# A change to a kernel

A Trainium2 kernel in Tile for eight cores. Each change is traced through the code before it is run; then its result is given, and at the end why.

## The inputs

The reference program's inputs, by name, type and shape, before any split over the cores:

~~~text
x: bfloat16 [64, 256, 256]
ctx_768: bfloat16 [64, 120, 192]
L0_xattn_Wq: bfloat16 [256, 256]
L0_xattn_Wk: bfloat16 [192, 256]
L0_xattn_Wv: bfloat16 [192, 256]
L0_xattn_Wo: bfloat16 [256, 256]
L0_xattn_bo: bfloat16 [256]
L0_ffn_ln1_g: bfloat16 [256]
L0_ffn_ln1_b: bfloat16 [256]
L0_ffn_w1: bfloat16 [1024, 256]
L0_ffn_b1: bfloat16 [1024]
L0_ffn_ln2_g: bfloat16 [1024]
L0_ffn_ln2_b: bfloat16 [1024]
L0_ffn_w2: bfloat16 [256, 1024]
L0_ffn_b2: bfloat16 [256]
~~~

## The kernel

This version passes the check below.

~~~python
from concourse import mybir
from concourse import bass
from concourse.libnrt import PhysicalAddress, get_dma_mask_from_physical, logical_to_physical_core_id
F32 = mybir.dt.float32
BF = mybir.dt.bfloat16
FH = mybir.dt.float16
ACT = mybir.ActivationFunctionType
OP = mybir.AluOpType
AX = mybir.AxisListType
ENG = mybir.EngineType
NCORES = 8
NG = 4
MAGIC = 1536.0
SCALE = 32.0 ** -0.5
EPS = 1e-5
def input_shard_spec():
    ax = ("core_a", "core_b", "hbm")
    return {"x": (ax, None, None), "ctx_768": (ax, None, None)}
def kernel(tc, ins, outs):
    nc = tc.nc
    V, S, T, G = nc.vector, nc.scalar, nc.tensor, nc.gpsimd
    out = outs[0]
    x, ctx = ins["x"], ins["ctx_768"]
    from contextlib import ExitStack
    with ExitStack() as st:
        cp = st.enter_context(tc.sbuf_pool(name="const", bufs=1))
        wp = st.enter_context(tc.sbuf_pool(name="work", bufs=2))
        pbig = st.enter_context(tc.psum_pool(name="pbig", bufs=2))
        pmid = st.enter_context(tc.psum_pool(name="pmid", bufs=2))
        ptr = st.enter_context(tc.psum_pool(name="ptr", bufs=2))
        recv = cp.tile([128, 8, NG, 1024], BF, name="recv")
        cc = st.enter_context(
            tc.collective(replica_groups=[list(range(NCORES))], shared_outs=[recv[:]], sems=NG)
        )
        pid = nc.sync.partition_id()
        cc.wait_entry_barrier(synchronizes=[recv[:]])
        xt = []
        for g in range(NG):
            t = cp.tile([128, 4, 256], BF, name=f"xt{g}")
            xt.append(t)
        def load_x(g):
            nc.sync.dma_start(
                out=xt[g][:].rearrange("p (b j) d -> p b (j d)", b=2),
                in_=x[2 * g : 2 * g + 2].rearrange("b (p j) d -> p b (j d)", p=128),
            )
        load_x(0)
        ctxs = cp.tile([120, 8, 192], BF, name="ctxs")
        S.dma_start(out=ctxs[:], in_=ctx[:].rearrange("b s d -> s b d"))
        wq = cp.tile([128, 2, 256], BF, name="wq")
        wk = cp.tile([128, 2, 256], BF, name="wk")
        wv = cp.tile([128, 2, 256], BF, name="wv")
        wo = cp.tile([128, 2, 256], BF, name="wo")
        for wt, nm in ((wk, "L0_xattn_Wk"), (wv, "L0_xattn_Wv")):
            S.dma_start(out=wt[:, 0, :], in_=ins[nm][0:128, :])
            S.dma_start(out=wt[0:64, 1, :], in_=ins[nm][128:192, :])
        nc.sync.dma_start(out=wq[:], in_=ins["L0_xattn_Wq"][:].rearrange("(k p) n -> p k n", p=128))
        wst = wp.tile([128, 2, 2048], BF, tag="wst", name="wst", bufs=1)
        w1s = wst[:, 0, :].rearrange("p (c d) -> p c d", c=8)
        w2s = wst[:, 1, :].rearrange("p (j h) -> p j h", j=2)
        load_x(1)
        nc.sync.dma_start(out=w1s, in_=ins["L0_ffn_w1"][:].rearrange("(c p) d -> p c d", p=128))
        nc.sync.dma_start(out=w2s, in_=ins["L0_ffn_w2"][:].rearrange("(j p) h -> p j h", p=128))
        nc.sync.dma_start(out=wo[:], in_=ins["L0_xattn_Wo"][:].rearrange("(k p) n -> p k n", p=128))
        bo_pad = cp.tile([128, 256], BF, name="bo_pad")
        b1_pad = cp.tile([128, 1024], BF, name="b1_pad")
        G.memset(bo_pad[:], 0.0)
        G.memset(b1_pad[:], 0.0)
        nc.sync.dma_start(out=bo_pad[0:1, :], in_=ins["L0_xattn_bo"][None, :])
        load_x(2)
        load_x(3)
        b2bc = cp.tile([128, 256], BF, name="b2bc")
        g1bc = cp.tile([128, 256], BF, name="g1bc")
        b1bc = cp.tile([128, 256], BF, name="b1bc")
        g2bc = cp.tile([128, 1024], BF, name="g2bc")
        be2bc = cp.tile([128, 1024], BF, name="be2bc")
        nc.sync.dma_start(out=b2bc[:], in_=ins["L0_ffn_b2"][None, :].to_broadcast([128, 256]))
        nc.sync.dma_start(out=g1bc[:], in_=ins["L0_ffn_ln1_g"][None, :].to_broadcast([128, 256]))
        nc.sync.dma_start(out=b1bc[:], in_=ins["L0_ffn_ln1_b"][None, :].to_broadcast([128, 256]))
        nc.sync.dma_start(out=g2bc[:], in_=ins["L0_ffn_ln2_g"][None, :].to_broadcast([128, 1024]))
        nc.sync.dma_start(out=be2bc[:], in_=ins["L0_ffn_ln2_b"][None, :].to_broadcast([128, 1024]))
        nc.sync.dma_start(out=b1_pad[0:1, :], in_=ins["L0_ffn_b1"][None, :])
        G.memset(wk[64:128, 1, :], 0.0)
        G.memset(wv[64:128, 1, :], 0.0)
        identb = cp.tile([128, 128], BF, name="identb")
        identh = cp.tile([128, 128], FH, name="identh")
        G.memset(identb[:], 0.0)
        G.affine_select(out=identb[:], in_=identb[:], compare_op=OP.not_equal, fill=1.0, base=0,
                        pattern=[[-1, 128]], channel_multiplier=1)
        V.tensor_copy(identh[:], identb[:])
        onesf = cp.tile([128, 128], F32, name="onesf")
        V.memset(onesf[:], 1.0)
        e0 = cp.tile([128, 128], BF, name="e0")
        G.memset(e0[:], 0.0)
        G.memset(e0[0:1, :], 1.0)
        mhalf = cp.tile([128, 4], F32, name="mhalf")
        G.memset(mhalf[:], -0.5)
        vaug = cp.tile([120, 8, 8, 33], BF, name="vaug")
        G.memset(vaug[:, :, :, 32:33], 1.0)
        ctxT = cp.tile([128, 2, 960], BF, name="ctxT")
        G.memset(ctxT[64:128, 1, :], 0.0)
        for k, w in ((0, 128), (1, 64)):
            ps = ptr.tile([128, 8, 128], BF, tag="tr", name="ps_ctxT")
            for b in range(8):
                T.transpose(ps[0:w, b, 0:120], ctxs[:, b, k * 128 : k * 128 + w], identb[0:120, 0:120])
            V.tensor_copy(ctxT[0:w, k, :].rearrange("p (b s) -> p b s", b=8), ps[0:w, :, 0:120])
        KT = cp.tile([128, 2, 960], BF, name="KT")
        for m in range(2):
            for hf in range(2):
                ps = pmid.tile([128, 512], F32, tag="mid", name="ps_K")
                for k in range(2):
                    T.matmul(ps[:, 0:480], wk[:, k, m * 128 : (m + 1) * 128],
                             ctxT[:, k, hf * 480 : (hf + 1) * 480], start=(k == 0), stop=(k == 1))
                S.copy(KT[:, m, hf * 480 : (hf + 1) * 480], ps[:, 0:480])
        for b2 in range(4):
            ps = pmid.tile([128, 512], F32, tag="mid", name="ps_V")
            for bb in range(2):
                b = 2 * b2 + bb
                for k in range(2):
                    T.matmul(ps[0:120, bb * 256 : (bb + 1) * 256], ctxT[:, k, b * 120 : (b + 1) * 120],
                             wv[:, k, :], start=(k == 0), stop=(k == 1))
            V.tensor_copy(vaug[:, 2 * b2 : 2 * b2 + 2, :, 0:32],
                          ps[0:120, :].rearrange("p (b h d) -> p b h d", b=2, h=8))
        recs = cp.tile([128, 16, 8], F32, name="recs")
        x1 = cp.tile([128, 16, 256], F32, name="x1")
        def ln_stats(src4, vscale, veps, tag):
            st_ = wp.tile([128, 4, 6], F32, tag=tag + "st", name="st_")
            mv = wp.tile([128, 4, 2], F32, tag=tag + "mv", name="mv")
            for t in range(4):
                V.bn_stats(st_[:, t, :], src4[:, t, :])
            for t in range(4):
                V.bn_aggr(mv[:, t, :], st_[:, t, :])
            ve = wp.tile([128, 4], F32, tag=tag + "ve", name="ve")
            V.tensor_scalar(ve[:], mv[:, :, 1], vscale, veps, op0=OP.mult, op1=OP.add)
            r = wp.tile([128, 4], F32, tag=tag + "r", name="r")
            G.tensor_tensor(r[:], ve[:], mhalf[:], op=OP.pow)
            nmr = wp.tile([128, 4], F32, tag=tag + "nmr", name="nmr")
            V.scalar_tensor_tensor(nmr[:], mv[:, :, 0], -1.0, r[:], op0=OP.mult, op1=OP.mult)
            return r, nmr
        stt_ = {}
        def attn1(g):
            r, nmr = ln_stats(xt[g], 1.0, EPS, "a")
            xh = wp.tile([128, 4, 256], BF, tag="xh", name="xh")
            for t in range(4):
                G.tensor_scalar(xh[:, t, :], xt[g][:, t, :], r[:, t : t + 1], nmr[:, t : t + 1],
                                op0=OP.mult, op1=OP.add)
            ps = ptr.tile([128, 2, 512], BF, tag="tr", name="ps_xT")
            for k in range(2):
                for t in range(4):
                    T.transpose(ps[:, k, t * 128 : (t + 1) * 128], xh[:, t, k * 128 : (k + 1) * 128], identb[:])
            xT = wp.tile([128, 2, 512], BF, tag="xT", name="xT")
            V.tensor_copy(xT[:], ps[:])
            qT = wp.tile([128, 2, 512], BF, tag="qT", name="qT")
            for m in range(2):
                pq = pmid.tile([128, 512], F32, tag="mid", name="pq")
                for k in range(2):
                    T.matmul(pq[:], wq[:, k, m * 128 : (m + 1) * 128], xT[:, k, :], start=(k == 0), stop=(k == 1))
                S.copy(qT[:, m, :], pq[:])
            stt_[g] = [qT]
        def attn2(g):
            qT = stt_[g][0]
            pts = []
            stt_[g].append(pts)
            for m in range(2):
                for i in range(2):
                    sc = pbig.tile([128, 2, 512], F32, tag="big", name="sc")
                    for b in range(2):
                        for hh in range(2):
                            r0 = 32 * (2 * i + hh)
                            T.matmul(sc[0:120, hh, b * 256 : (b + 1) * 256],
                                     KT[r0 : r0 + 32, m, (2 * g + b) * 120 : (2 * g + b + 1) * 120],
                                     qT[r0 : r0 + 32, m, b * 256 : (b + 1) * 256], start=True, stop=True)
                    pt = wp.tile([120, 2, 512], BF, tag="pt", name="pt", bufs=6)
                    S.activation(pt[:], sc[0:120], ACT.Exp, scale=SCALE)
                    pts.append(pt)
        def attn3(g):
            pts = stt_[g][1]
            at = wp.tile([128, 4, 256], BF, tag="at", name="at")
            for t in range(4):
                pv = ptr.tile([128, 512], F32, tag="tr", name="pv")
                for h in range(8):
                    T.matmul(pv[:, h * 33 : (h + 1) * 33], pts[h // 2][:, h % 2, t * 128 : (t + 1) * 128],
                             vaug[:, 2 * g + t // 2, h, :], start=True, stop=True)
                pvv = pv[:, 0:264].rearrange("p (h e) -> p h e", h=8)
                rec = recs[:, 4 * g + t, :]
                V.reciprocal(rec, pvv[:, :, 32])
                V.tensor_tensor(at[:, t, :].rearrange("p (h e) -> p h e", h=8), pvv[:, :, 0:32],
                                rec.unsqueeze(2).to_broadcast([128, 8, 32]), op=OP.mult)
            ps = ptr.tile([128, 2, 512], BF, tag="tr", name="ps_aT")
            for k in range(2):
                for t in range(4):
                    T.transpose(ps[:, k, t * 128 : (t + 1) * 128], at[:, t, k * 128 : (k + 1) * 128], identb[:])
            aT = wp.tile([128, 2, 512], BF, tag="aT", name="aT")
            S.copy(aT[:], ps[:])
            for tt in range(2):
                po = pmid.tile([128, 512], F32, tag="mid", name="po")
                for j in range(2):
                    t = 2 * tt + j
                    o = po[:, j * 256 : (j + 1) * 256]
                    for k in range(2):
                        T.matmul(o, aT[:, k, t * 128 : (t + 1) * 128], wo[:, k, :], start=(k == 0), stop=False)
                    T.matmul(o, e0[:], bo_pad[:], start=False, stop=True)
                V.tensor_tensor(x1[:, 4 * g + 2 * tt : 4 * g + 2 * tt + 2, :],
                                po[:].rearrange("p (j d) -> p j d", j=2), xt[g][:, 2 * tt : 2 * tt + 2, :], op=OP.add)
            G.tensor_tensor(xt[g][:], x1[:, 4 * g : 4 * g + 4, :], b2bc[:].unsqueeze(1).to_broadcast([128, 4, 256]),
                            op=OP.add)
        w1T = cp.tile([128, 2, 1024], FH, name="w1T")
        w2T = cp.tile([128, 8, 256], BF, name="w2T")
        g2s = cp.tile([128, 1024], BF, name="g2s")
        swv = cp.tile([128, 4], F32, name="swv")
        def ffn_weights():
            wsum = wp.tile([128, 2], F32, tag="wsum", name="wsum")
            tq = wp.tile([128, 2, 2048], FH, tag="tq", name="tq", bufs=1)
            for wi in range(2):
                S.activation(tq[:, wi, :], wst[:, wi, :], ACT.Abs, accum_out=wsum[:, wi : wi + 1])
            ps = ptr.tile([128, 512], F32, tag="tr", name="ps_ws")
            T.matmul(ps[:, 0:2], onesf[:], wsum[:], start=True, stop=True)
            V.tensor_scalar(swv[:, 0:2], ps[:, 0:2], 1.0 / 262144.0, 1e-5, op0=OP.mult, op1=OP.max)
            V.reciprocal(swv[:, 2:4], swv[:, 0:2])
            for wi in range(2):
                V.tensor_scalar(tq[:, wi, :], wst[:, wi, :], swv[:, 2 + wi : 3 + wi], MAGIC, op0=OP.mult, op1=OP.add)
                V.tensor_scalar(tq[:, wi, :], tq[:, wi, :], MAGIC + 1.0, MAGIC - 1.0, op0=OP.min, op1=OP.max)
                if wi == 0:
                    t3 = tq[:, 0, :].rearrange("p (c d) -> p c d", c=8)
                    for k in range(2):
                        ps = ptr.tile([128, 1024], FH, tag="tr", name="ps_w1")
                        for c in range(8):
                            T.transpose(ps[:, c * 128 : (c + 1) * 128], t3[:, c, k * 128 : (k + 1) * 128], identh[:])
                        V.tensor_scalar(w1T[:, k, :], ps[:], -MAGIC, None, op0=OP.add)
                else:
                    t3 = tq[:, 1, :].rearrange("p (j h) -> p j h", j=2)
                    for q in range(2):
                        ps = ptr.tile([128, 4, 256], FH, tag="tr", name="ps_w2")
                        for c in range(4):
                            for j in range(2):
                                T.transpose(ps[:, c, j * 128 : (j + 1) * 128],
                                            t3[:, j, (4 * q + c) * 128 : (4 * q + c + 1) * 128], identh[:])
                        V.tensor_scalar(w2T[:, 4 * q : 4 * q + 4, :], ps[:], -MAGIC, None, op0=OP.add)
            G.tensor_scalar(g2s[:], g2bc[:], 32.0, 0.0, op0=OP.mult, op1=OP.add)
        fs = {}
        def ffn0(g):
            xg = x1[:, 4 * g : 4 * g + 4, :]
            r, nmr = ln_stats(xg, 1.0 + EPS, EPS * EPS, "f")
            z = wp.tile([128, 4, 256], FH, tag="xh", name="z")
            for t in range(4):
                G.tensor_scalar(z[:, t, :], xg[:, t, :], r[:, t : t + 1], nmr[:, t : t + 1], op0=OP.mult, op1=OP.add)
            G.tensor_tensor(z[:], z[:], g1bc[:].unsqueeze(1).to_broadcast([128, 4, 256]), op=OP.mult)
            h = wp.tile([128, 4, 256], FH, tag="at", name="h")
            V.tensor_tensor(h[:], z[:], b1bc[:].unsqueeze(1).to_broadcast([128, 4, 256]), op=OP.add)
            am = wp.tile([128, 4], F32, tag="am", name="am")
            V.tensor_reduce(am[:], h[:], axis=AX.X, op=OP.max, apply_absolute_value=True)
            a1 = wp.tile([128, 4], F32, tag="a1", name="a1")
            V.tensor_scalar(a1[:], am[:], EPS, 1.0 / 127.0, op0=OP.max, op1=OP.mult)
            s1 = wp.tile([128, 4], F32, tag="s1", name="s1")
            V.reciprocal(s1[:], a1[:])
            a1w = wp.tile([128, 4], F32, tag="a1w", name="a1w")
            V.tensor_scalar(a1w[:], a1[:], swv[:, 0:1], None, op0=OP.mult)
            for t in range(4):
                V.tensor_scalar(h[:, t, :], h[:, t, :], s1[:, t : t + 1], MAGIC, op0=OP.mult, op1=OP.add)
                V.tensor_scalar(h[:, t, :], h[:, t, :], -MAGIC, a1w[:, t : t + 1], op0=OP.add, op1=OP.mult)
            ps = ptr.tile([128, 2, 512], FH, tag="tr", name="ps_hT")
            for k in range(2):
                for t in range(4):
                    T.transpose(ps[:, k, t * 128 : (t + 1) * 128], h[:, t, k * 128 : (k + 1) * 128], identh[:])
            hT = wp.tile([128, 2, 512], FH, tag="aT", name="hT")
            S.copy(hT[:], ps[:])
            fs[("hT", g)] = hT
        def ffn1(i):
            hT = fs[("hT", i // 4)]
            t = i % 4
            pu = pbig.tile([128, 1024], F32, tag="big", name="pu")
            for hf in range(2):
                o = pu[:, hf * 512 : (hf + 1) * 512]
                for k in range(2):
                    T.matmul(o, hT[:, k, t * 128 : (t + 1) * 128], w1T[:, k, hf * 512 : (hf + 1) * 512],
                             start=(k == 0), stop=False)
                T.matmul(o, e0[:], b1_pad[:, hf * 512 : (hf + 1) * 512], start=False, stop=True)
            u = wp.tile([128, 1024], FH, tag="u", name="u", bufs=3)
            su = wp.tile([128, 8], F32, tag="su", name="su", bufs=6)
            S.activation(u[:], pu[:], ACT.Gelu, accum_out=su[:, 0:1])
            junk = wp.tile([128, 1024], FH, tag="junk", name="junk", bufs=1)
            S.activation(junk[:], u[:], ACT.Square, accum_out=su[:, 1:2])
            fs[("u", i)] = (u, su)
        def ffn2(i):
            u, su = fs[("u", i)]
            V.tensor_scalar(su[:, 2:3], su[:, 0:1], -1.0 / 1024.0, None, op0=OP.mult)
            V.scalar_tensor_tensor(su[:, 3:4], su[:, 2:3], su[:, 0:1], su[:, 1:2], op0=OP.mult, op1=OP.add)
            V.tensor_scalar(su[:, 3:4], su[:, 3:4], 0.0, 1024.0 * EPS, op0=OP.max, op1=OP.add)
            G.tensor_tensor(su[:, 4:5], su[:, 3:4], mhalf[:, 0:1], op=OP.pow)
            V.tensor_scalar(u[:], u[:], su[:, 2:3], su[:, 4:5], op0=OP.add, op1=OP.mult)
            hg = wp.tile([128, 1024], FH, tag="hg", name="hg", bufs=3)
            G.tensor_tensor(hg[:], u[:], g2s[:], op=OP.mult)
            V.tensor_tensor(hg[:], hg[:], be2bc[:], op=OP.add)
            fs[("hg", i)] = hg
        def ffn3(i):
            hg = fs[("hg", i)]
            am2 = wp.tile([128, 4], F32, tag="am2", name="am2", bufs=6)
            V.tensor_reduce(am2[:, 0:1], hg[:], axis=AX.X, op=OP.max, apply_absolute_value=True)
            V.tensor_scalar(am2[:, 1:2], am2[:, 0:1], EPS, 1.0 / 127.0, op0=OP.max, op1=OP.mult)
            V.reciprocal(am2[:, 2:3], am2[:, 1:2])
            V.tensor_tensor(am2[:, 3:4], am2[:, 1:2], swv[:, 1:2], op=OP.mult)
            if i % 4:
                S.activation(hg[:], hg[:], ACT.Copy, scale=am2[:, 2:3], bias=MAGIC)
            else:
                V.tensor_scalar(hg[:], hg[:], am2[:, 2:3], MAGIC, op0=OP.mult, op1=OP.add)
            fs[("am", i)] = am2
        def ffn4(i):
            hg, am2 = fs[("hg", i)], fs[("am", i)]
            ps = ptr.tile([128, 1024], FH, tag="tr", name="ps_q2")
            for c in range(8):
                T.transpose(ps[:, c * 128 : (c + 1) * 128], hg[:, c * 128 : (c + 1) * 128], identh[:])
            q2T = wp.tile([128, 8, 128], BF, tag="q2T", name="q2T")
            S.activation(q2T[:].rearrange("p c d -> p (c d)"), ps[:], ACT.Copy, bias=-MAGIC)
            py = pmid.tile([128, 512], F32, tag="mid", name="py")
            for c in range(8):
                T.matmul(py[:, 0:256], q2T[:, c, :], w2T[:, c, :], start=(c == 0), stop=(c == 7))
            ot = xt[i // 4][:, i % 4, :]
            V.scalar_tensor_tensor(ot, py[:, 0:256], am2[:, 3:4], ot, op0=OP.mult, op1=OP.add)
        oview = out[:].rearrange("(r b) (p j) d -> p r b (j d)", r=8, p=128)
        def send(g):
            cc.remote_dma_broadcast_einops(recv[:, :, g, :], xt[g][:].rearrange("p t d -> p (t d)"),
                                           remote_sem=cc.sems[g], repeat="R p f -> S p R f")
        def store(g):
            cc.wait_inc(cc.sems[g], 16, acquire=[recv[:, :, g, :]])
            for b in range(2):
                nc.sync.dma_start(out=oview[:, :, 2 * g + b, :], in_=recv[:, :, g, b * 512 : (b + 1) * 512],
                                  cond=(pid == 0))
        attn1(0)
        for g in range(NG):
            if g + 1 < NG:
                attn1(g + 1)
            attn2(g)
            if g == 0:
                ffn_weights()
            if g > 0:
                attn3(g - 1)
        ffn0(0)
        attn3(NG - 1)
        for sstep in range(16 + 3):
            if sstep - 3 >= 0:
                ffn4(sstep - 3)
                if (sstep - 3) % 4 == 3:
                    send((sstep - 3) // 4)
            if 0 <= sstep - 2 < 16:
                ffn3(sstep - 2)
            if 0 <= sstep - 1 < 16:
                ffn2(sstep - 1)
            if sstep < 16:
                if sstep % 4 == 1 and sstep // 4 + 1 < NG:
                    ffn0(sstep // 4 + 1)
                ffn1(sstep)
            if sstep >= 10 and (sstep - 10) % 4 == 0:
                store((sstep - 10) // 4)
        store(NG - 1)
~~~

## The check

Each version is built for the chip and then run in the instruction-level simulator with its race detector on. The run must end, and the outputs must be finite and agree with the reference within bounds. A version can fail by a data race, a semaphore race, a deadlock, NaN or inf, wrong values, a read of memory that it has not written, or a refusal by the build. The simulator fills memory that was never written with NaN and refuses most reads of bytes that still belong to an earlier tile. Tile gives a tile its slot at its first write; tiles of one tag take their slots in the order in which the code first writes them, while other ready work may be reordered; a deadlock over slots is found when the kernel is built.

## Change 1, to the kernel above

~~~diff
--- before.py
+++ after.py
@@ -237,13 +237,18 @@
                         V.tensor_scalar(w2T[:, 4 * q : 4 * q + 4, :], ps[:], -MAGIC, None, op0=OP.add)
             G.tensor_scalar(g2s[:], g2bc[:], 32.0, 0.0, op0=OP.mult, op1=OP.add)
         fs = {}
-        def ffn0(g):
+        def ffn0a(g):
             xg = x1[:, 4 * g : 4 * g + 4, :]
             r, nmr = ln_stats(xg, 1.0 + EPS, EPS * EPS, "f")
             z = wp.tile([128, 4, 256], FH, tag="xh", name="z")
             for t in range(4):
                 G.tensor_scalar(z[:, t, :], xg[:, t, :], r[:, t : t + 1], nmr[:, t : t + 1], op0=OP.mult, op1=OP.add)
+            fs[("z", g)] = z
+        def ffn0b(g):
+            z = fs[("z", g)]
             G.tensor_tensor(z[:], z[:], g1bc[:].unsqueeze(1).to_broadcast([128, 4, 256]), op=OP.mult)
+        def ffn0c(g):
+            z = fs[("z", g)]
             h = wp.tile([128, 4, 256], FH, tag="at", name="h")
             V.tensor_tensor(h[:], z[:], b1bc[:].unsqueeze(1).to_broadcast([128, 4, 256]), op=OP.add)
             am = wp.tile([128, 4], F32, tag="am", name="am")
@@ -254,6 +259,9 @@
             V.reciprocal(s1[:], a1[:])
             a1w = wp.tile([128, 4], F32, tag="a1w", name="a1w")
             V.tensor_scalar(a1w[:], a1[:], swv[:, 0:1], None, op0=OP.mult)
+            fs[("h", g)] = (h, s1, a1w)
+        def ffn0d(g):
+            h, s1, a1w = fs[("h", g)]
             for t in range(4):
                 V.tensor_scalar(h[:, t, :], h[:, t, :], s1[:, t : t + 1], MAGIC, op0=OP.mult, op1=OP.add)
                 V.tensor_scalar(h[:, t, :], h[:, t, :], -MAGIC, a1w[:, t : t + 1], op0=OP.add, op1=OP.mult)
@@ -287,7 +295,7 @@
             V.tensor_scalar(su[:, 3:4], su[:, 3:4], 0.0, 1024.0 * EPS, op0=OP.max, op1=OP.add)
             G.tensor_tensor(su[:, 4:5], su[:, 3:4], mhalf[:, 0:1], op=OP.pow)
             V.tensor_scalar(u[:], u[:], su[:, 2:3], su[:, 4:5], op0=OP.add, op1=OP.mult)
-            hg = wp.tile([128, 1024], FH, tag="hg", name="hg", bufs=3)
+            hg = wp.tile([128, 1024], FH, tag="hg", name="hg", bufs=4)
             G.tensor_tensor(hg[:], u[:], g2s[:], op=OP.mult)
             V.tensor_tensor(hg[:], hg[:], be2bc[:], op=OP.add)
             fs[("hg", i)] = hg
@@ -333,21 +341,25 @@
                 ffn_weights()
             if g > 0:
                 attn3(g - 1)
-        ffn0(0)
+        parts = (ffn0a, ffn0b, ffn0c, ffn0d)
+        for f in parts:
+            f(0)
         attn3(NG - 1)
-        for sstep in range(16 + 3):
-            if sstep - 3 >= 0:
+        for sstep in range(16 + 5):
+            if sstep >= 3 and sstep - 3 < 16:
                 ffn4(sstep - 3)
-                if (sstep - 3) % 4 == 3:
-                    send((sstep - 3) // 4)
+            if sstep >= 7 and (sstep - 7) % 4 == 0 and sstep < 16:
+                send((sstep - 7) // 4)
             if 0 <= sstep - 2 < 16:
                 ffn3(sstep - 2)
             if 0 <= sstep - 1 < 16:
                 ffn2(sstep - 1)
             if sstep < 16:
-                if sstep % 4 == 1 and sstep // 4 + 1 < NG:
-                    ffn0(sstep // 4 + 1)
+                if sstep // 4 + 1 < NG:
+                    parts[sstep % 4](sstep // 4 + 1)
                 ffn1(sstep)
-            if sstep >= 10 and (sstep - 10) % 4 == 0:
-                store((sstep - 10) // 4)
-        store(NG - 1)
+            if sstep >= 11 and (sstep - 11) % 4 == 0 and sstep < 20:
+                store((sstep - 11) // 4)
+        send(3)
+        store(2)
+        store(3)
~~~

### Trace

1. The hunks in order.
- `ffn0` is cut into `ffn0a` to `ffn0d`. Tile `z` (tag `xh`) passes through `fs[("z", g)]`, and `h`, `s1`, `a1w` pass through `fs[("h", g)]`.
- `hg` goes from `bufs=3` to `bufs=4`.
- The first call becomes a loop over `parts` for group 0.
- The step loop runs to 21, with new guards for `ffn4` and `send`. One part of `ffn0` runs per step.
- `store` in the loop moves to steps from 11, under `sstep < 20`. After the loop come `send(3)`, `store(2)`, `store(3)`. These touch `cc.sems`, `recv`, `xt` and `out`.

2. Names handed between the parts. For group 0 all four parts run back to back, so the operations keep their order. For group 1, step 0 runs `ffn0a(1)`, which writes `fs[("z",1)]`. Step 1 runs `ffn0b(1)`, which multiplies `z` in place on G. Step 2 runs `ffn0c(1)`, which writes `h`, `s1` and `a1w`. Step 3 runs `ffn0d(1)`, which quantises `h`, transposes it and writes `fs[("hT",1)]`. `ffn1(4)` reads that at step 4. Group 3 runs at steps 8 to 11, and `ffn1(12)` reads at step 12. At step 12 `sstep // 4 + 1` is 4, so nothing further runs. Every key exists before its read.

3. Is the source ready? `ffn0a(1)` reads `x1[:, 4:8, :]`, written by `attn3(1)` before the loop. `ffn0a(3)` at step 8 reads rows 12 to 15 from `attn3(3)`, also before the loop. `swv` comes from `ffn_weights` in the first loop. No new operand is introduced: G still touches only SBUF, so the rule that GpSimd cannot reach PSUM is kept.

4. Slots of the longer-lived tiles. Tag `xh` has two slots: `z(0)` is finished before `z(1)` matters, and `z(2)` is first written at step 4, after `z(1)`'s last read at step 2. Tag `at`: `h(0)`, then `at(3)`, then `h(1)` at step 2; both earlier tiles have their last readers already written in the code. Tags `s1` and `a1w` have two slots and one live group.

5. Tag `aT` needs more care. The first writes are `hT(0)`, the `aT` of `attn3(3)`, then `hT(1)` at step 3. `ffn1(3)` still reads `hT(0)` after that point in the code. Can `hT(1)` wait on a release that lies behind it? The `aT` of `attn3(3)` has its last reader, the `po` matmuls, before the loop, so one of the two slots comes free without `ffn1(3)`. Allocation takes a free slot, and the earlier version wrote `hT(1)` at step 1 with more reads of `hT(0)` still ahead. At step 7, `hT(2)` can take the slot of `hT(0)`, whose last read was at step 3. No cycle arises here.

6. PSUM tag `tr` and the `hg` slots. The transposes of `ffn0d` now sit at step 3 beside one `ps_q2`; each `ps` is drained by its own S copy or activation right after, so two slots suffice. `hg(i)` is written at step i+1 and last read by `ffn4` at step i+3, so three are live and four slots hold them. Does the extra 2048 bytes fit? The constants total about 129.4 thousand bytes, of which `recv` is 65536. The large work tags total about 69.6 thousand with the new `hg`. Small tiles add around two thousand. About 201 thousand stands against the roughly 208 KiB usable that the Trainium skill's SBUF page gives, so space is not the issue.

7. The sends. Steps 7, 11 and 15 satisfy the guard, giving `send(0)`, `send(1)`, `send(2)`. `ffn4(3)` runs at step 6, `ffn4(7)` at step 10 and `ffn4(11)` at step 14, so each `xt[g]` is complete. `ffn4(15)` runs at step 18, and `send(3)` follows the loop. Each group is sent exactly once, so `cc.sems[g]` receives one round of increments from the eight cores.

8. The stores. The guard is `sstep >= 11 and (sstep - 11) % 4 == 0 and sstep < 20`. Step 11 gives `store(0)`, step 15 gives `store(1)`. Step 19 is inside `range(21)`, 19 - 11 = 8 is divisible by 4, and 19 < 20, so `store(2)` runs there. After the loop the code runs `send(3)`, `store(2)`, `store(3)`. So `store(2)` is issued twice, where the earlier version issued each group once.

9. What does the second `store(2)` do? Its first line is `cc.wait_inc(cc.sems[g], 16, acquire=[recv[:, :, g, :]])` with g = 2. The first call consumes the 16 that `send(2)` on all cores supplies. By its name, the call waits for a further increment of 16, which makes the second target 32 on `cc.sems[2]`. The only producer is `remote_sem=cc.sems[2]` in `send(2)`, called once at step 15, so the total stays at 16. `send(3)` raises `cc.sems[3]`, not this one. The body of `wait_inc` is not printed. Were it an absolute wait for 16, the repeat would only write the same bytes to `out` again, in tracked order.

10. Is another fault met earlier? The cross-core order of the first three stores is sound, since every core sends group 2 at step 15 before its wait at step 19. The remaining new accesses closed above.

11. Forecast. The duplicated `store(2)` is certain from the loop bounds. Read as a relative wait, it asks for sixteen increments that no core sends, so every core would stop there with `store(3)` behind it. The residue of doubt is the unprinted meaning of `wait_inc`, under which the repeat might be harmless. A hang is the expected first failure.

Verdict before the run: it deadlocks (chance of passing: 12 in 100).

### Result

The version deadlocked.

~~~text
concourse.bass_interp.DeadlockException: Deadlock detected!
 Core 1 deadlocked waiting for Sem97 (barrier_Pool_Activation_PE_DVE_SP_release), sem=0 is_ge 1 in instruction I-3019
 Core 1 deadlocked waiting for Sem97 (barrier_Pool_Activation_PE_DVE_SP_release), sem=0 is_ge 1 in instruction I-3021
~~~

## Trying a fix

Steps 8 and 9 of the trace found this fault: `store(2)` is issued at step 19 and again after the loop, announcing 32 on `cc.sems[2]` against the 16 that `send(2)` brings. The message shows only core 1's barrier semaphore Sem97, at 0 of 1 in I-3019 and I-3021; that this barrier likely stands behind the unmet count is inferred.

~~~diff
--- before.py
+++ after.py
@@ -362,4 +362,3 @@
                 store((sstep - 11) // 4)
         send(3)
-        store(2)
         store(3)
~~~

With the repeat gone, steps 11, 15 and 19 store groups 0, 1 and 2 and the tail stores group 3, so each of the four semaphores is announced 16 once and receives 16 once. The patch adds no tile, write or wait. The remaining risk is a fault the hang hid: a slot order around `aT`, or a wrong value from the split parts. Both looked closed, since the keys and last readers stand in order, so a pass is expected. Chance of passing: 90 in 100.

The patched version passed the check.

The run confirms that dropping the tail's repeated `store(2)` ends the deadlock, with outputs inside the bounds; the patched version was not run on a chip. The patch cures the fault and gives up nothing of the change: the four parts, the later sends and the step 19 store stay. The other place to mend is the loop guard, where a bound of 19 would leave `store(2)` to the tail. The larger `bufs=4` was not tested alone.

## Why change 1 failed

The deciding rule, one arriving count per announced count, comes from the tools' source; the double call comes from the code. As called here, `cc.wait_inc` executes nothing itself, yet each call adds to what is announced, and the kernel end waits for every announced count.

Before the change the loop stored groups 0 to 2, at steps 10, 14 and 18 of a 19-step loop, and the tail only group 3.

A chip should hang too: the program was built, and the Trainium skill's page on debugging hangs lists unsatisfiable semaphore waits as a cause of hangs. Chip: not run.

The trace in hindsight. The forecast was right, by the real cause. Step 8 decided it, counting `store(2)` at step 19 and again after the loop; step 9 completed it with 32 announced against 16 supplied.

Step 9 is false in "The first call consumes the 16": the call executes nothing and consumes nothing; it announces a count that this core's later accesses to `recv[:, :, 2, :]` wait for. Its 32 and 16 recount correctly.

Step 9 also kept open an absolute wait for 16, since the body of `wait_inc` is not printed. That doubt, repeated in step 11, is settled: the announcements add up. Step 11's "every core would stop there with `store(3)` behind it" is too wide as a statement about the call, which holds no engine. The repeated store's reads of `recv` wait for 32, and they can hold the sync queue with `store(3)` behind them; the kernel end waits too.

The sums in step 6 recount to 129440 and 69632 bytes. Its "three are live" for `hg` is false in code order: `ffn4(i)` reads `hg(i)` at step i+3 before `ffn2(i+2)` writes the next tile, so at most two are live. The conclusion that four slots hold them stands.

To carry over. When sends or stores move between a stepped loop and its tail, list every step that meets each new guard, add the tail calls, and check that the counts announced per semaphore equal those its sends supply.
